# Layer-0 score bias moved from a PE seed matmul into the DVE row-maximum step

A Trainium2 kernel in raw Bass, reviewed for correctness before it was run.

## The reference

~~~python
import numpy as np
import jax
import jax.numpy as jnp
def _softmax(x, axis=-1):
    return jax.nn.softmax(x, axis=axis)
def _gelu(x):
    return jax.nn.gelu(x, approximate=True)
def _silu(x):
    return jax.nn.silu(x)
def _sigmoid(x):
    return jax.nn.sigmoid(x)
def _layernorm(x, axis=-1, eps=1e-05):
    m = jnp.mean(x, axis=axis, keepdims=True)
    v = jnp.var(x, axis=axis, keepdims=True)
    return (x - m) / jnp.sqrt(v + eps)
def _scatter_add(tgt, idx, src, axis=0):
    return tgt.at[idx].add(src)
def _segment_sum(src, seg, n):
    return jax.ops.segment_sum(src, seg, n)
kernel_name = 'mk_xattn_ffn_d2_seqx_r4_38396b'
def setup_inputs(seed: int=0):
    np.random.seed(seed)
    _w = jnp.asarray
    def _rec_inputs():
        import jax
        import jax.numpy as jnp
        _rk = jax.random.key(seed)
        x = -0.0002928 + 1 * jax.random.normal(jax.random.fold_in(_rk, 1), (64, 128, 256), jnp.float32)
        _lenS = 128 - jax.random.randint(jax.random.fold_in(_rk, 7), (64,), 0, max(1, 128 // 4) + 1, jnp.int32)
        _lenS2 = 128 - jax.random.randint(jax.random.fold_in(_rk, 8), (64,), 0, max(1, 128 // 4) + 1, jnp.int32)
        _ctx_1024P = jax.random.normal(jax.random.fold_in(_rk, 11), (64, 16, 256), jnp.float32)
        _ctx_1024c = jax.random.dirichlet(jax.random.fold_in(_rk, 511), 0.3 * jnp.ones((16,), jnp.float32), (64, 128))
        _ctx_1024t = jnp.einsum('bsk,bkd->bsd', _ctx_1024c, _ctx_1024P)
        _ctx_1024t = _ctx_1024t * jax.lax.rsqrt(jnp.mean(jnp.square(_ctx_1024t)) + 1e-12) * 0.953939
        ctx_1024 = -1.39393e-06 + 0.999914 * (_ctx_1024t + 0.3 * jax.random.normal(jax.random.fold_in(_rk, 611), (64, 128, 256), jnp.float32))
        _validS = jnp.arange(128)[None, :] < _lenS[:, None]
        _validS2 = jnp.arange(128)[None, :] < _lenS2[:, None]
        _causal = jnp.tril(jnp.ones((128, 128), dtype=bool))
        mask_Bx1xSxS2_if1 = jnp.where(jnp.ones((64, 1, 128, 128), dtype=bool), 1, 0).astype(jnp.int32)
        return (x, ctx_1024, _lenS2, mask_Bx1xSxS2_if1)
    x, ctx_1024, _lenS2, mask_Bx1xSxS2_if1 = _rec_inputs()
    def _L0_xattn_setup():
        import jax, jax.numpy as jnp
        import numpy as np
        D_MODEL = 256
        H = 16
        D_K = D_MODEL // H
        NEG_INF = -1000000000.0
        key = jax.random.key(seed)
        ks = jax.random.split(key, 12)
        B, S = (2, 512)
        scale = 1.0 / np.sqrt(D_MODEL)
        inp = {'q': jax.random.normal(ks[0], (B, S, D_MODEL), dtype=jnp.float32), 'k': jax.random.normal(ks[1], (B, S, D_MODEL), dtype=jnp.float32), 'v': jax.random.normal(ks[2], (B, S, D_MODEL), dtype=jnp.float32), 'mask': jnp.ones((B, 1, S, S), dtype=jnp.int32), 'w_q': jax.random.normal(ks[3], (D_MODEL, D_MODEL), dtype=jnp.float32) * scale, 'b_q': jnp.zeros((D_MODEL,), dtype=jnp.float32), 'w_k': jax.random.normal(ks[4], (D_MODEL, D_MODEL), dtype=jnp.float32) * scale, 'b_k': jnp.zeros((D_MODEL,), dtype=jnp.float32), 'w_v': jax.random.normal(ks[5], (D_MODEL, D_MODEL), dtype=jnp.float32) * scale, 'b_v': jnp.zeros((D_MODEL,), dtype=jnp.float32), 'w_o': jax.random.normal(ks[6], (D_MODEL, D_MODEL), dtype=jnp.float32) * scale, 'b_o': jnp.zeros((D_MODEL,), dtype=jnp.float32)}
        return inp
    _L0_xattn_all = _L0_xattn_setup()
    _L0_xattn_in = {k: v for k, v in _L0_xattn_all.items() if k in ('w_q', 'b_q', 'w_k', 'b_k', 'w_v', 'b_v', 'w_o', 'b_o')}
    del _L0_xattn_all
    def _L0_ffn_setup():
        import jax, jax.numpy as jnp
        import numpy as np
        EPS = 1e-05
        def _quantize(W):
            gamma = jnp.mean(jnp.abs(W))
            return jnp.clip(jnp.round(W / (gamma + EPS)), -1.0, 1.0)
        key = jax.random.key(seed)
        k_x, k_w1, k_b1, k_w2, k_b2 = jax.random.split(key, 5)
        n_embd = 256
        d_ff = 4 * n_embd
        B, S = (4, 1024)
        bound1 = 1.0 / np.sqrt(n_embd)
        bound2 = 1.0 / np.sqrt(d_ff)
        x = jax.random.normal(k_x, (B, S, n_embd), dtype=jnp.float32)
        W1 = jax.random.uniform(k_w1, (d_ff, n_embd), jnp.float32, -bound1, bound1)
        b1 = jax.random.uniform(k_b1, (d_ff,), jnp.float32, -bound1, bound1)
        W2 = jax.random.uniform(k_w2, (n_embd, d_ff), jnp.float32, -bound2, bound2)
        b2 = jax.random.uniform(k_b2, (n_embd,), jnp.float32, -bound2, bound2)
        return {'x': x, 'W1': W1, 'b1': b1, 'W2': W2, 'b2': b2}
    _L0_ffn_all = _L0_ffn_setup()
    _L0_ffn_in = {k: v for k, v in _L0_ffn_all.items() if k in ('W1', 'b1', 'W2', 'b2')}
    del _L0_ffn_all
    def _L1_xattn_setup():
        import jax, jax.numpy as jnp
        import numpy as np
        import math
        NEG = -1000000.0
        key = jax.random.key(seed)
        ks = jax.random.split(key, 8)
        B, S, D = (4, 512, 256)
        std = 1.0 / math.sqrt(D)
        return {'queries': jax.random.normal(ks[0], (B, S, D), jnp.float32), 'keys': jax.random.normal(ks[1], (B, S, D), jnp.float32), 'values': jax.random.normal(ks[2], (B, S, D), jnp.float32), 'valid_len': jax.random.randint(ks[3], (B,), 1, S, dtype=jnp.int64 if jax.config.jax_enable_x64 else jnp.int32), 'W_q': jax.random.normal(ks[4], (D, D), jnp.float32) * std, 'W_k': jax.random.normal(ks[5], (D, D), jnp.float32) * std, 'W_v': jax.random.normal(ks[6], (D, D), jnp.float32) * std, 'W_o': jax.random.normal(ks[7], (D, D), jnp.float32) * std}
    _L1_xattn_all = _L1_xattn_setup()
    _L1_xattn_in = {k: v for k, v in _L1_xattn_all.items() if k in ('W_q', 'W_k', 'W_v', 'W_o')}
    del _L1_xattn_all
    def _L1_ffn_setup():
        import jax, jax.numpy as jnp
        import numpy as np
        E = 8
        D = 256
        DO = 256
        R = 64
        H = 64
        B, T = (8, 512)
        key = jax.random.key(seed)
        ks = jax.random.split(key, 12)
        s = lambda k, shape, fan: jax.random.normal(k, shape, jnp.float32) / np.sqrt(fan)
        return {'x': jax.random.normal(ks[0], (B, T, D), jnp.float32), 'W_base': s(ks[1], (D, DO), D), 'b_base': jnp.zeros((DO,), jnp.float32), 'Wd1': s(ks[2], (E, D, H), D), 'bd1': jnp.zeros((E, H), jnp.float32), 'Wd2': s(ks[3], (E, H, D), H), 'bd2': jnp.zeros((E, D), jnp.float32), 'Wa_down': s(ks[4], (E, D, R), D), 'ba_down': jnp.zeros((E, R), jnp.float32), 'Wa_up': s(ks[5], (E, R, DO), R), 'ba_up': jnp.zeros((E, DO), jnp.float32)}
    _L1_ffn_all = _L1_ffn_setup()
    _L1_ffn_in = {k: v for k, v in _L1_ffn_all.items() if k in ('W_base', 'b_base', 'Wd1', 'bd1', 'Wd2', 'bd2', 'Wa_down', 'ba_down', 'Wa_up', 'ba_up')}
    del _L1_ffn_all
    return {'x': x, 'ctx_1024': ctx_1024, '_lenS2': _lenS2, 'mask_Bx1xSxS2_if1': mask_Bx1xSxS2_if1, 'L0_xattn_w_q': _L0_xattn_in['w_q'], 'L0_xattn_b_q': _L0_xattn_in['b_q'], 'L0_xattn_w_k': _L0_xattn_in['w_k'], 'L0_xattn_b_k': _L0_xattn_in['b_k'], 'L0_xattn_w_v': _L0_xattn_in['w_v'], 'L0_xattn_b_v': _L0_xattn_in['b_v'], 'L0_xattn_w_o': _L0_xattn_in['w_o'], 'L0_xattn_b_o': _L0_xattn_in['b_o'], 'L0_ffn_W1': _L0_ffn_in['W1'], 'L0_ffn_b1': _L0_ffn_in['b1'], 'L0_ffn_W2': _L0_ffn_in['W2'], 'L0_ffn_b2': _L0_ffn_in['b2'], 'L1_xattn_W_q': _L1_xattn_in['W_q'], 'L1_xattn_W_k': _L1_xattn_in['W_k'], 'L1_xattn_W_v': _L1_xattn_in['W_v'], 'L1_xattn_W_o': _L1_xattn_in['W_o'], 'L1_ffn_W_base': _L1_ffn_in['W_base'], 'L1_ffn_b_base': _L1_ffn_in['b_base'], 'L1_ffn_Wd1': _L1_ffn_in['Wd1'], 'L1_ffn_bd1': _L1_ffn_in['bd1'], 'L1_ffn_Wd2': _L1_ffn_in['Wd2'], 'L1_ffn_bd2': _L1_ffn_in['bd2'], 'L1_ffn_Wa_down': _L1_ffn_in['Wa_down'], 'L1_ffn_ba_down': _L1_ffn_in['ba_down'], 'L1_ffn_Wa_up': _L1_ffn_in['Wa_up'], 'L1_ffn_ba_up': _L1_ffn_in['ba_up']}
def reference(x, ctx_1024, _lenS2, mask_Bx1xSxS2_if1, L0_xattn_w_q, L0_xattn_b_q, L0_xattn_w_k, L0_xattn_b_k, L0_xattn_w_v, L0_xattn_b_v, L0_xattn_w_o, L0_xattn_b_o, L0_ffn_W1, L0_ffn_b1, L0_ffn_W2, L0_ffn_b2, L1_xattn_W_q, L1_xattn_W_k, L1_xattn_W_v, L1_xattn_W_o, L1_ffn_W_base, L1_ffn_b_base, L1_ffn_Wd1, L1_ffn_bd1, L1_ffn_Wd2, L1_ffn_bd2, L1_ffn_Wa_down, L1_ffn_ba_down, L1_ffn_Wa_up, L1_ffn_ba_up):
    import jax
    import jax.numpy as jnp
    def _L0_xattn_ref(q, k, v, mask, w_q, b_q, w_k, b_k, w_v, b_v, w_o, b_o):
        import jax, jax.numpy as jnp
        import numpy as np
        D_MODEL = 256
        H = 16
        D_K = D_MODEL // H
        NEG_INF = -1000000000.0
        B, S, _ = q.shape
        query = q @ w_q + b_q
        key_p = k @ w_k + b_k
        value = v @ w_v + b_v
        def split(x):
            return x.reshape(B, S, H, D_K).transpose(0, 2, 1, 3)
        query, key_p, value = (split(query), split(key_p), split(value))
        scores = jnp.einsum('bhqd,bhkd->bhqk', query, key_p) / jnp.sqrt(jnp.asarray(D_K, dtype=query.dtype))
        scores = jnp.where(mask == 0, NEG_INF, scores)
        attn = jax.nn.softmax(scores, axis=-1)
        out = jnp.einsum('bhqk,bhkd->bhqd', attn, value)
        out = out.transpose(0, 2, 1, 3).reshape(B, S, H * D_K)
        return out @ w_o + b_o
    def _L0_ffn_ref(x, W1, b1, W2, b2):
        import jax, jax.numpy as jnp
        import numpy as np
        EPS = 1e-05
        def _quantize(W):
            gamma = jnp.mean(jnp.abs(W))
            return jnp.clip(jnp.round(W / (gamma + EPS)), -1.0, 1.0)
        Wq1 = _quantize(W1)
        Wq2 = _quantize(W2)
        h = jax.nn.relu(jnp.einsum('bsd,fd->bsf', x, Wq1) + b1)
        out = jnp.einsum('bsf,df->bsd', h, Wq2) + b2
        return out
    def _L1_xattn_ref(queries, keys, values, valid_len, W_q, W_k, W_v, W_o):
        import jax, jax.numpy as jnp
        import numpy as np
        import math
        NEG = -1000000.0
        NUM_HEADS = 16
        B, S, D = queries.shape
        hd = D // NUM_HEADS
        def split_heads(x):
            return x.reshape(B, -1, NUM_HEADS, hd).transpose(0, 2, 1, 3)
        q = split_heads(queries @ W_q.T)
        k = split_heads(keys @ W_k.T)
        v = split_heads(values @ W_v.T)
        scale = 1.0 / math.sqrt(hd)
        scores = jnp.einsum('bhqd,bhkd->bhqk', q, k) * scale
        kpos = jnp.arange(scores.shape[-1])
        pad_mask = kpos[None, None, None, :] >= valid_len[:, None, None, None]
        scores = jnp.where(pad_mask, NEG, scores)
        attn = jax.nn.softmax(scores, axis=-1)
        out = jnp.einsum('bhqk,bhkd->bhqd', attn, v)
        out = out.transpose(0, 2, 1, 3).reshape(B, -1, D)
        return out @ W_o.T
    def _L1_ffn_ref(x, W_base, b_base, Wd1, bd1, Wd2, bd2, Wa_down, ba_down, Wa_up, ba_up):
        import jax, jax.numpy as jnp
        import numpy as np
        E = 8
        D = 256
        DO = 256
        R = 64
        H = 64
        B, T = (8, 512)
        base = jnp.einsum('btd,do->bto', x, W_base) + b_base
        h = jax.nn.relu(jnp.einsum('btd,edh->ebth', x, Wd1) + bd1[:, None, None, :])
        recon = jnp.einsum('ebth,ehd->ebtd', h, Wd2) + bd2[:, None, None, :]
        losses = jnp.mean((recon - x[None]) ** 2, axis=(2, 3))
        idx = jnp.argmin(losses, axis=0)
        a = jax.nn.relu(jnp.einsum('btd,bdr->btr', x, Wa_down[idx]) + ba_down[idx][:, None, :])
        adapter_out = jnp.einsum('btr,bro->bto', a, Wa_up[idx]) + ba_up[idx][:, None, :]
        return base + adapter_out
    x = x + _L0_xattn_ref(_layernorm(x, axis=-1), ctx_1024, ctx_1024, mask_Bx1xSxS2_if1, L0_xattn_w_q, L0_xattn_b_q, L0_xattn_w_k, L0_xattn_b_k, L0_xattn_w_v, L0_xattn_b_v, L0_xattn_w_o, L0_xattn_b_o)
    x = x + _L0_ffn_ref(_layernorm(x, axis=-1), L0_ffn_W1, L0_ffn_b1, L0_ffn_W2, L0_ffn_b2)
    x = x + _L1_xattn_ref(_layernorm(x, axis=-1), ctx_1024, ctx_1024, _lenS2, L1_xattn_W_q, L1_xattn_W_k, L1_xattn_W_v, L1_xattn_W_o)
    x = x + _L1_ffn_ref(_layernorm(x, axis=-1), L1_ffn_W_base, L1_ffn_b_base, L1_ffn_Wd1, L1_ffn_bd1, L1_ffn_Wd2, L1_ffn_bd2, L1_ffn_Wa_down, L1_ffn_ba_down, L1_ffn_Wa_up, L1_ffn_ba_up)
    return x
_drawn_inputs = setup_inputs
def setup_inputs(seed=0):
    import zlib
    import numpy as np
    out = dict(_drawn_inputs(seed))
    spreads = {'L0_xattn_b_q': (0.0, 0.423),
     'L0_xattn_b_k': (0.0, 2.0),
     'L0_xattn_b_v': (0.0, 0.1),
     'L0_xattn_b_o': (0.0, 0.1),
     'L1_ffn_b_base': (0.0, 2.0),
     'L1_ffn_bd1': (0.0, 0.8),
     'L1_ffn_bd2': (0.0, 0.8),
     'L1_ffn_ba_down': (0.0, 2.0),
     'L1_ffn_ba_up': (0.0, 2.0)}
    factors = {'L0_ffn_b1': 8.0,
     'L0_ffn_b2': 183.411,
     'L1_xattn_W_q': 8.0,
     'L1_xattn_W_k': 8.0,
     'L1_xattn_W_v': 8.0,
     'L1_xattn_W_o': 8.0,
     'L1_ffn_W_base': 8.0,
     'L1_ffn_Wd1': 8.0,
     'L1_ffn_Wd2': 8.0,
     'L1_ffn_Wa_down': 8.0,
     'L1_ffn_Wa_up': 8.0}
    for name, (base, spread) in spreads.items():
        noise = np.random.default_rng([zlib.crc32(name.encode()), seed]).standard_normal(out[name].shape)
        drawn = base * np.exp(spread * noise) if base else spread * noise
        out[name] = jnp.asarray(drawn.astype(out[name].dtype))
    for name, factor in factors.items():
        out[name] = (out[name] * factor).astype(out[name].dtype)
    return out
~~~

## The kernel before

This version passed the check below.

Parts that the change does not touch are left out, as marked.

~~~python
from contextlib import ExitStack
import numpy as np
import concourse.bass as bass
from concourse import mybir
F32 = mybir.dt.float32
F16 = mybir.dt.float16
BF16 = mybir.dt.bfloat16
I32 = mybir.dt.int32
U32 = mybir.dt.uint32
ALU = mybir.AluOpType
ACT = mybir.ActivationFunctionType
AX = mybir.AxisListType
RADD = bass.bass_isa.ReduceOp.add
P = 128
B = 64
D = 256
KD = D // P
H = 16
HD = D // H
F = 1024
KF = F // P
E = 8
R = 64
PB = 2
NP = B // PB
T = PB * P
AW = KD * R + D + 1
QUADS = 4 * PB
UNITS = 2 * PB
PAIRS = H // 2
UH = H // 2
ROWS = 4 * HD + 3
MASK_ROW = 4 * HD
EPS = 1e-5
ROUND = 1.5 * 2.0 ** 23
SCALE = 0.25
NEG = -1e30
BIG16 = 65504.0
M_DOWN = 2.0 ** -15
M_UP = -32768.0
NX = 6
NC = 4
NR = 3
XN = (1, 0, 1, 0)
BODY = 16
FIRST = -20
END = BODY * (NP - 1) + 84
DENSE = ("T2", "mT11", "rec2", "rec3", "O0", "rec4", "rec5", "q1", "rec6", "rec7", "v0", "T1", "mT00", "F1_0", "loss",
         "F1_1", "k0", "F1_2", "k1", "mT01", "F1_3", "T0", "O1", "down", "cnt", "q0", "up", "mT10", "T3", "F2",
         "hd0", "hd1", "v1", "rec0", "rec1")
def at(t, o):
    p, rest = divmod(t - o, BODY)
    return (p,) if rest == 0 and 0 <= p < NP else ()
def ring(l, p):
    return (2 * p + 5 * l) % NR
class Signal:
    def __init__(self, sem, per=1):
        self.sem, self.per, self.known = sem, per, {}
    def done(self, eng, p, n=None):
        if p < 0:
            return
        value = p * self.per + (self.per if n is None else n + 1)
        if self.known.get(eng, 0) < value:
            self.known[eng] = value
            eng.wait_ge(self.sem, value)
def build(nc, x, lens, mask, mask_t, wq0, bq0, wk0, bk0, wv0, bv0, wo0, bo0, w1t, b1, w2t, b2,
          wq1, wk1, wv1, wo1, w_base, wd1, bd1, wd2, bd2, adapters, ctx_in, out):
    with ExitStack() as ctx:
        def sb(name, shape, dt):
            return ctx.enter_context(nc.sbuf_tensor(name, shape, dt))
        def pb(name):
            return ctx.enter_context(nc.psum_tensor(name, [P, 512], F32))
        def sem(name):
            return ctx.enter_context(nc.semaphore(name))
        def signal(name, per=1):
            return Signal(sem(name), per)
        def dram(name, shape, dt):
            return nc.dram_tensor(name, shape, dt, kind="Internal").ap()
# ... lines 79 to 96 left out
        ident16 = sb("ident16", [P, P], F16)
        identb = sb("identb", [P, P], BF16)
        onesb = sb("onesb", [P, P], BF16)
        ones = sb("ones", [P, 1], F32)
        sel = sb("sel", [P, 2, 2 * HD], F32)
        mhalf = sb("mhalf", [P, PB], F32)
        kpos = sb("kpos", [B, P], F32)
        lens_c = sb("lens_c", [B, 1], I32)
        lens_r = sb("lens_r", [P, B], I32)
        len_f = sb("len_f", [B, 1], F32)
        len_k = sb("len_k", [B, 1], F32)
        lenpos = sb("lenpos", [P, B], F32)
        len_rows = sb("len_rows", [B, P], F16)
        const_rows = sb("const_rows", [1, 3, T], F16)
        gam = sb("gam", [P, 8], F32)
        xr = sb("xr", [P, NX, PB, D], F32)
        ctxT = sb("ctxT", [P, NC, KD * T], F32)
        xn = sb("xn", [P, 2, PB, D], F32)
        xT0 = sb("xT0", [P, KD, T], F32)
        xs16 = sb("xs16", [P, 2, KD, T], F16)
        xT2 = sb("xT2", [P, KD, T], F32)
        xT3 = sb("xT3", [P, 2, KD, T], F32)
        stats = sb("stats", [P, 4, PB, 6], F32)
        mv = sb("mv", [P, 4, PB, 2], F32)
        veps = sb("veps", [P, 4, PB], F32)
        rstd = sb("rstd", [P, 4, PB], F32)
        mq_ld = sb("mq_ld", [P, PB, P], I32)
        mt_ld = sb("mt_ld", [P, PB, P], I32)
        mqf = sb("mqf", [P, PB, P], F32)
        mtb = sb("mtb", [P, PB, P], BF16)
        allc = sb("allc", [P, PB], F32)
        anyc = sb("anyc", [P, PB], F32)
        anyb = sb("anyb", [P, T], BF16)
        bias0 = sb("bias0", [P, 2, PB, P], BF16)
        keep = sb("keep", [P, 2, PB, P], F32)
        packed = [[sb(f"packed{l}{j}", [P, 2, KD, T], F16) for j in range(2)] for l in range(2)]
        qs = sb("qs", [P, NR, H, T], F16)
        ks = sb("ks", [P, NR, H, T], F16)
        v2 = [sb(f"v2_{l}", [P, PB, PAIRS, 3, HD], F32) for l in range(2)]
        mx = sb("mx", [P, 2, PB, H], F32)
        m16 = sb("m16", [P, 2, PB, 2, H], F16)
        mrows = sb("mrows", [2 * H, 2, PB, P], F16)
        pT = sb("pT", [P, 4, 512], F32)
        rden = sb("rden", [P, 2, T], F32)
        attT = sb("attT", [P, 2, PB, 2, P], F32)
        work = sb("work", [P, 2, 2, T], F32)
        hhl = sb("hhl", [P, 2, KF, T], F16)
        hd = sb("hd", [P, E // 2, T], F32)
        dif = sb("dif", [P, 2, 2, KD, T], F32)
        acc = sb("acc", [P, E, PB], F32)
        lneg = sb("lneg", [1, PB, E], F32)
        lmax = sb("lmax", [1, PB, 8], F32)
        lidx = sb("lidx", [1, PB, 8], U32)
        adapter = sb("adapter", [P, PB, AW], F32)
        aT = sb("aT", [R + 2, T], F32)
        w1_ld = dif[:].rearrange("p a s k t -> p (a s k t)")
        w2_ld = hhl[:].rearrange("p a k t -> p (a k t)").bitcast(F32)
        bq_ld = work[0:65, 0, 0]
        bq_rest = work[0:65, 0, 1]
        bq_part = xs16[0:65, 0, 0].bitcast(BF16)
        S = pb("psS")
        X = pb("psX")
        V = pb("psV")
        DB = [pb(f"psD{k}") for k in range(5)]
# ... lines 161 to 169 left out
        cnt_ready = signal("cnt_ready")
        s_ready = [signal(f"s_ready{l}", QUADS) for l in range(2)]
        st_ready = [signal(f"st_ready{l}", QUADS) for l in range(2)]
        mT_ready = [signal(f"mT_ready{l}", PB) for l in range(2)]
# ... lines 174 to 192 left out
        a_relu = signal("a_relu", PB)
        max_done = [signal(f"max_done{l}", QUADS) for l in range(2)]
        m_high = [signal(f"m_high{l}", PB) for l in range(2)]
        m_low = [signal(f"m_low{l}", PB) for l in range(2)]
# ... lines 197 to 217 left out
        any_col = signal("any_col")
        bias_ready = signal("bias_ready", PB)
        veps_ready = [signal(f"veps_ready{s}") for s in range(4)]
        pow_done = [signal(f"pow_done{s}") for s in range(4)]
# ... lines 222 to 240 left out
        STACK = 16 * 9
# ... lines 242 to 245 left out
        def rows(w):
            return w.rearrange("(k p) n -> p k n", p=P)
        def col(b):
            return b.rearrange("(k p) -> p k", p=P)
        def everywhere(b):
            return b.rearrange("(a n) -> a n", a=1).to_broadcast([P, D])
        EARLY = [(wk[0][:], rows(wk0)), (bks[:], col(bk0)), (wq[0][:], rows(wq0)), (bob[:], everywhere(bo0)),
                 (wv[0][:], rows(wv0)), (bvb[:], everywhere(bv0))]
        EARLY += [(bq_ld[32 * k:32 * k + 1], bq0.rearrange("(a n) -> a n", a=1)) for k in range(3)]
        LATE = [(wo[0][:], rows(wo0)), (b2b[:], everywhere(b2)), (b1s[:], col(b1)), (wk[1][:], rows(wk1)),
# ... lines 256 to 262 left out
        def _(sp):
# ... lines 264 to 281 left out
            def stack(l, j, p):
# ... lines 283 to 294 left out
                if j:
                    if l:
                        src = len_dram[PB * p:PB * p + PB].rearrange("(o b) t -> o (b t)", o=1)
                    else:
                        src = const_dram[0:1]
                    sp.dma_start(dst[MASK_ROW:MASK_ROW + 1], src.unsqueeze(1).to_broadcast([1, H, T]))\
                        .then_inc(stacked[l][p % 2], 16)
            def maxima(l, p, b):
                mT_copied[l].done(sp, p, b)
                for n in range(2):
                    sp.dma_start(qs[MASK_ROW + 1 + n:MASK_ROW + 2 + n, ring(l, p), :, b * P:b * P + P],
                                 mrows[H * n:H * n + H, l, b]).then_inc(m_landed[l], 16)
            def gather(p):
# ... lines 308 to 318 left out
            load(0)
            with nc.allow_non_contiguous_dma(reason="biases, one or a few for each partition, once"):
                sp.wait_ge(bq_zero, 1)
                for dst, src in EARLY:
                    sp.dma_start(dst, src).then_inc(w_early, 16)
                sp.dma_start(lens_c[:], lens.rearrange("(n a) -> n a", a=1)).then_inc(len_loaded, 16)
                sp.dma_start(lens_r[:], lens.rearrange("(a n) -> a n", a=1).to_broadcast([P, B])).then_inc(len_loaded, 16)
                sp.dma_start(w1_ld.rearrange("p (k f) -> p k f", k=KD), rows(w1t)).then_inc(ffn_w_loaded, 16)
                sp.dma_start(w2_ld.rearrange("p (k d) -> p k d", k=KF), rows(w2t)).then_inc(ffn_w_loaded, 16)
# ... lines 328 to 334 left out
                for n in range(NR):
                    sp.dma_start(qs[MASK_ROW:MASK_ROW + 1, n], const_dram[1:2].unsqueeze(1).to_broadcast([1, H, T]))\
                        .then_inc(rows_loaded, 16)
                    for k in range(2):
                        sp.dma_start(ks[MASK_ROW + 1 + k:MASK_ROW + 2 + k, n],
                                     const_dram[2:3].unsqueeze(1).to_broadcast([1, H, T])).then_inc(rows_loaded, 16)
            for t in range(FIRST, END):
                for p in at(t, -14):
# ... lines 343 to 369 left out
        @block.gpsimd
        def _(pool):
            nc.gpsimd.memset(work[0:65, 0, 0], 0.0).then_inc(bq_zero, 1)
            nc.gpsimd.memset(ident[:], 0.0).then_inc(consts_set, 1)
            nc.gpsimd.memset(sel[:], 0.0).then_inc(consts_set, 1)
            nc.gpsimd.memset(ones[:], 1.0).then_inc(consts_ready, 1)
            nc.gpsimd.memset(onesb[:], 1.0).then_inc(consts_ready, 1)
            nc.gpsimd.memset(mhalf[:], -0.5).then_inc(consts_ready, 1)
            nc.gpsimd.iota(kpos[:], pattern=[[1, P]], base=0, channel_multiplier=0,
                           allow_small_or_imprecise_dtypes=True).then_inc(consts_ready, 1)
            pool.wait_ge(consts_set, 2)
            nc.gpsimd.affine_select(out=ident[:], in_=ident[:], compare_op=ALU.not_equal, fill=1.0,
                                    base=0, pattern=[[-1, P]], channel_multiplier=1).then_inc(consts_set, 1)
            nc.gpsimd.memset(sel[:, 0, 0:HD], 1.0).then_inc(consts_ready, 1)
            nc.gpsimd.memset(sel[:, 1, HD:2 * HD], 1.0).then_inc(consts_ready, 1)
            pool.wait_ge(consts_set, 3)
            nc.gpsimd.tensor_copy(ident16[:], ident[:]).then_inc(consts_ready, 1)
            nc.gpsimd.tensor_copy(identb[:], ident[:]).then_inc(consts_ready, 1)
            pool.wait_ge(consts_ready, 8)
            def mask_parts(p):
                pool.wait_ge(mask_loaded[p % 2], 32 * (p // 2 + 1))
                all_col.done(pool, p - 1)
                bias_ready.done(pool, p - 1)
                nc.gpsimd.tensor_scalar(mqf[:], mq_ld[:], 0.0, None, ALU.is_equal).then_inc(mask_q.sem, 1)
                cnt_ready.done(pool, p - 1)
                keep_ready.done(pool, p - 1)
                nc.gpsimd.tensor_scalar(mtb[:], mt_ld[:], 0.0, None, ALU.is_equal).then_inc(mask_k.sem, 1)
            def mask_bias(p):
                all_col.done(pool, p)
                mask_q.done(pool, p)
                s_ready[0].done(pool, p - 2)
                for b in range(PB):
                    nc.gpsimd.tensor_scalar(bias0[:, p % 2, b], mqf[:, b], allc[:, b:b + 1], NEG, ALU.subtract,
                                            ALU.mult).then_inc(bias_ready.sem, 1)
            def rstd_of(s, p):
                moments[s].done(pool, p)
                pow_done[s].done(pool, p - 1)
                nc.gpsimd.tensor_scalar(veps[:, s], mv[:, s, :, 1], EPS, None, ALU.add).then_inc(veps_ready[s].sem, 1)
                veps_ready[s].done(pool, p)
                normed[s].done(pool, p - 1)
                nc.gpsimd.tensor_tensor(rstd[:, s], veps[:, s], mhalf[:], ALU.pow).then_inc(pow_done[s].sem, 1)
                pow_done[s].done(pool, p)
                if s == 0:
                    all_col.done(pool, p)
                    rstd_ready[0].done(pool, p - 1)
                    nc.gpsimd.tensor_scalar(anyc[:], allc[:], -1.0, 1.0, ALU.mult, ALU.add).then_inc(any_col.sem, 1)
                    any_col.done(pool, p)
                    nc.gpsimd.tensor_tensor(rstd[:, s], rstd[:, s], anyc[:], ALU.mult).then_inc(rstd_ready[s].sem, 1)
                    rstd_ready[s].done(pool, p)
                if s == 2:
                    nc.gpsimd.tensor_tensor(rstd[:, s], rstd[:, s], lenpos[:, PB * p:PB * p + PB], ALU.mult)\
                        .then_inc(rstd_ready[s].sem, 1)
                    rstd_ready[s].done(pool, p)
            def normalise(s, p):
                if s in (0, 1):
                    T_ready[s + 2].done(pool, p - 3)
                    T_ready[s].done(pool, p - 1)
                else:
                    T_ready[s - 2].done(pool, min(p + 2, NP - 1))
                    T_ready[s].done(pool, p - 1)
                for b in range(PB):
                    nc.gpsimd.tensor_scalar(xn[:, XN[s], b], xr[:, p % NX, b], mv[:, s, b, 0:1], rstd[:, s, b:b + 1],
                                            ALU.subtract, ALU.mult).then_inc(normed[s].sem, 1)
            def add_bias(n, p):
                normed[n].done(pool, p)
                nc.gpsimd.tensor_tensor(xr[:, p % NX], xr[:, p % NX],
                                        (b2b if n else bob)[:].unsqueeze(1).to_broadcast([P, PB, D]),
                                        ALU.add).then_inc(bias_added[n].sem, 1)
            def apply_mask(p, j):
                exp_done[0].done(pool, p, j)
                keep_ready.done(pool, p)
                blk = pT[:, j % 4].rearrange("p (a t) -> p a t", a=4)
                nc.gpsimd.tensor_tensor(blk, blk, keep[:, p % 2, j // 4].unsqueeze(1).to_broadcast([P, 4, P]),
                                        ALU.mult).then_inc(masked.sem, 1)
            for t in range(FIRST, END):
# ... lines 445 to 611 left out
        def _(dve):
            def quantise(n):
# ... lines 614 to 617 left out
                if step == 0:
                    dve.wait_ge(gamma_sum, w + 1)
                    nc.vector.tensor_scalar(gam[:, 4 + w:5 + w], gam[:, 2 + w:3 + w], 1.0 / (F * D), EPS, ALU.mult,
                                            ALU.add).then_inc(quant, 1)
                elif step == 1:
                    nc.vector.reciprocal(gam[:, 6 + w:7 + w], gam[:, 4 + w:5 + w]).then_inc(quant, 1)
                elif step == 2:
                    nc.vector.tensor_scalar(ld, ld, gam[:, 6 + w:7 + w], ROUND, ALU.mult, ALU.add).then_inc(quant, 1)
                elif step == 3:
                    nc.vector.tensor_scalar(ld, ld, ROUND, 1.0, ALU.subtract, ALU.min).then_inc(quant, 1)
                else:
                    nc.vector.tensor_scalar(dst[:].rearrange("p k n -> p (k n)"), ld, -1.0, None, ALU.max)\
                        .then_inc(quant, 1)
            def statistics(s, p):
# ... lines 632 to 644 left out
            def any_of(p):
                mask_q.done(dve, p)
                any_col.done(dve, p - 1)
                bias_ready.done(dve, p - 1)
                nc.vector.tensor_reduce(allc[:], mqf[:], AX.X, ALU.min).then_inc(all_col.sem, 1)
            def any_rows(p):
                cnt_ready.done(dve, p)
# ... lines 652 to 654 left out
                masked.done(dve, p - 2)
                nc.vector.scalar_tensor_tensor(out=keep[:, p % 2].rearrange("p b t -> p (b t)"), in0=src, scalar=P - 0.5,
                                               in1=mtb[:].rearrange("p b t -> p (b t)"), op0=ALU.is_gt,
                                               op1=ALU.is_ge).then_inc(keep_ready.sem, 1)
            def low(l, j, p):
                (k_high if j else q_high)[l].done(dve, p)
                src = bank[f"{'qk'[j]}{l}"]
                sig = (k_low if j else q_low)[l]
                if l == 0 and j:
                    for m in range(KD):
                        ins = nc.vector.scalar_tensor_tensor(out=packed[l][j][:, 1, m], in0=src[:, m * T:m * T + T],
                                                             scalar=bks[:, m:m + 1], in1=packed[l][j][:, 0, m],
                                                             op0=ALU.add, op1=ALU.subtract)
                    ins.then_inc(sig.sem, 1)
                else:
                    nc.vector.tensor_tensor(packed[l][j][:, 1].rearrange("p m t -> p (m t)"), src[:],
                                            packed[l][j][:, 0].rearrange("p m t -> p (m t)"), ALU.subtract)\
                        .then_inc(sig.sem, 1)
            def values0(p):
                v_ready[0].done(dve, p)
                mix_ready[0].done(dve, p - 1)
                for b in range(PB):
                    ins = nc.vector.tensor_tensor(v2[0][:, b, :, 0:3:2, :],
                                                  bank["v0"][:, b * D:b * D + D].rearrange("p (a s d) -> p a s d", a=PAIRS, s=2),
                                                  bvb[:].rearrange("p (a s d) -> p a s d", a=PAIRS, s=2), ALU.add)
                ins.then_inc(v0_copied.sem, 1)
            def maximum(l, p, j):
                b, half, s = j // 4, j % 4 // 2, j % 2
                s_ready[l].done(dve, p, j)
                m_low[l].done(dve, p - 1, b)
                nc.vector.reduce_max(mx[:, l, b, half * UH + s:half * UH + s + UH - 1:2],
                                     S[:].rearrange("p (a t) -> p a t", a=4), AX.X).then_inc(max_done[l].sem, 1)
            def split_max(l, p, b):
                max_done[l].done(dve, p, 4 * b + 3)
                mT_ready[l].done(dve, p - 1, b)
                nc.vector.tensor_scalar(m16[:, l, b, 0], mx[:, l, b], M_DOWN, None, ALU.mult).then_inc(m_high[l].sem, 1)
                m_high[l].done(dve, p, b)
                nc.vector.scalar_tensor_tensor(out=m16[:, l, b, 1], in0=mx[:, l, b], scalar=M_DOWN, in1=m16[:, l, b, 0],
                                               op0=ALU.mult, op1=ALU.subtract).then_inc(m_low[l].sem, 1)
            def scale_out(l, p, b):
                mix_ready[l].done(dve, p, 2 * b + 1)
                if b:
                    scaled[l].done(dve, p, 0)
                else:
                    scaled[l].done(dve, p - 1)
                nc.vector.reciprocal(rden[:, l], V[:, T:2 * T]).then_inc(recip_done[l].sem, 1)
                recip_done[l].done(dve, p, b)
                o_ready[l].done(dve, p - 1)
                nc.vector.tensor_tensor(attT[:, l, b].rearrange("p h t -> p (h t)"), V[:, 0:T], rden[:, l], ALU.mult)\
                    .then_inc(scaled[l].sem, 1)
            def add_att(l, p):
                o_ready[l].done(dve, p)
                if l == 0:
                    bias_added[0].done(dve, p)
                normed[2 * l].done(dve, p)
                blk = xr[:, p % NX].rearrange("p b d -> p (b d)")
                nc.vector.tensor_tensor(blk, bank[f"O{l}"][:], blk, ALU.add).then_inc(att_added[l].sem, 1)
            def x_lows(p):
                xT_copied[1].done(dve, p)
                nc.vector.tensor_tensor(xs16[:, 1].rearrange("p k t -> p (k t)"), bank["T1"][:],
                                        xs16[:, 0].rearrange("p k t -> p (k t)"), ALU.subtract).then_inc(x_low.sem, 1)
            def h_lows(p, j):
# ... lines 717 to 719 left out
            def add_ffn(p):
                f2_ready.done(dve, p)
                bias_added[1].done(dve, p)
                blk = xr[:, p % NX].rearrange("p b d -> p (b d)")
                nc.vector.tensor_tensor(blk, bank["F2"][:], blk, ALU.add).then_inc(ffn_added.sem, 1)
            def differences(p, m):
                rec_ready.done(dve, p, m)
# ... lines 727 to 730 left out
                for s in range(2):
                    for k in range(KD):
                        nc.vector.scalar_tensor_tensor(
                            out=dif[:, m % 2, s, k], in0=bank[f"rec{2 * m + s}"][:, k * T:k * T + T],
                            scalar=bd2s[:, 2 * m + s, k:k + 1], in1=xT3[:, p % 2, k], op0=ALU.add,
                            op1=ALU.subtract).then_inc(diffed.sem, 1)
            def choose(p):
# ... lines 738 to 743 left out
                for b in range(PB):
                    nc.vector.max(lmax[:, b], lneg[:, b]).then_inc(best_loss.sem, 1)
                if p:
                    dve.wait_ge(gathered, 16 * PB * p)
# ... lines 748 to 750 left out
            def add_up(p):
                up_ready.done(dve, p)
                blk = xr[:, p % NX].rearrange("p b d -> p (b d)")
                nc.vector.tensor_tensor(blk, bank["up"][:], blk, ALU.add).then_inc(y_ready.sem, 1)
            for k, value in enumerate((0.0, BIG16, M_UP)):
                nc.vector.memset(const_rows[:, k], value).then_inc(rows_set, 1)
# ... lines 757 to 779 left out
            for t in range(FIRST, END):
# ... lines 781 to 830 left out
                if t == 0:
                    dve.wait_ge(ffn_w_loaded, 32)
                    for w, ld in enumerate((w1_ld, w2_ld)):
                        nc.vector.tensor_reduce(gam[:, w:w + 1], ld, AX.X, ALU.add, apply_absolute_value=True)\
                            .then_inc(gamma_part, 1)
                if 2 <= t < 12:
                    quantise(t - 2)
                if t == 12:
                    dve.wait_ge(quant, 10)
        @block.tensor
        def _(pe):
            holder = {}
            def claim(place, consumer, p, n=None):
                if place in holder:
                    last, pair, event = holder[place]
                    last.done(pe, pair, event)
                holder[place] = (consumer, p, n)
            def dense(name, consumer, p, n=None):
                claim(DENSE.index(name) % 5, consumer, p, n)
                return bank[name]
            def turn(s, p):
                dst = dense(f"T{s}", x_low if s == 1 else xT_copied[s], p)
                normed[s].done(pe, p)
                for k in range(KD):
                    for b in range(PB):
                        ins = nc.tensor.transpose(dst[:, k * T + b * P:k * T + b * P + P],
                                                  xn[:, XN[s], b, k * P:k * P + P], ident[:])
                ins.then_inc(T_ready[s].sem, 1)
            def count(p):
                dst = dense("cnt", keep_ready, p)
                mask_k.done(pe, p)
                nc.tensor.matmul(dst[:, 0:T], onesb[:], mtb[:].rearrange("p b t -> p (b t)"), start=True, stop=True)\
                    .then_inc(cnt_ready.sem, 1)
            def keys(l, p):
                dst = dense(f"k{l}", k_low[l], p)
                pe.wait_ge(ctx_loaded[p % 2], 16 * (p // 2 + 1))
                for m in range(KD):
                    for k in range(KD):
                        ins = nc.tensor.matmul(dst[:, m * T:m * T + T], wk[l][:, k, m * P:m * P + P],
                                               ctxT[:, p % NC, k * T:k * T + T], start=(k == 0), stop=(k == KD - 1))
                ins.then_inc(k_ready[l].sem, 1)
            def queries(l, p):
                dst = dense(f"q{l}", q_low[l], p)
                xT_copied[2 * l].done(pe, p)
                src = (xT2 if l else xT0)
                if l == 0:
                    any_row.done(pe, p)
                for m in range(KD):
                    for k in range(KD):
                        ins = nc.tensor.matmul(dst[:, m * T:m * T + T], wq[l][:, k, m * P:m * P + P], src[:, k],
                                               start=(k == 0), stop=(l == 1 and k == KD - 1))
                    if l == 0:
                        ins = nc.tensor.matmul(dst[:, m * T:m * T + T], bqr[:, m * P:m * P + P], anyb[0:65],
                                               start=False, stop=True)
                ins.then_inc(q_ready[l].sem, 1)
            def values(l, p):
                dst = dense(f"v{l}", v1_copied if l else v0_copied, p)
                for b in range(PB):
                    for k in range(KD):
                        ins = nc.tensor.matmul(dst[:, b * D:b * D + D], ctxT[:, p % NC, k * T + b * P:k * T + b * P + P],
                                               wv[l][:, k], start=(k == 0), stop=(k == KD - 1))
                ins.then_inc(v_ready[l].sem, 1)
            def scores(l, p, j):
                b, half, s, r = j // 4, j % 4 // 2, j % 2, ring(l, p)
                claim("S", max_done[l], p, j)
                if j == 0:
                    pe.wait_ge(stacked[l][p % 2], STACK * (p // 2 + 1))
                t0 = b * P
                if l == 0:
                    bias_ready.done(pe, p, b)
                    nc.tensor.matmul(S[:].rearrange("p (a t) -> p a t", a=4), identb[:],
                                     bias0[:, p % 2, b].unsqueeze(1).to_broadcast([P, 4, P]), start=True, stop=False)
                for a in range(4):
                    h = half * UH + 2 * a + s
                    ins = nc.tensor.matmul(S[:, a * P:a * P + P], qs[0:MASK_ROW + l, r, h, t0:t0 + P],
                                           ks[0:MASK_ROW + l, r, h, t0:t0 + P], start=(l == 1),
                                           stop=(l == 1 or a == 3))
                ins.then_inc(s_ready[l].sem, 1)
            def turn_max(l, p, b):
                dst = dense(f"mT{l}{b}", mT_copied[l], p, b)
                m_low[l].done(pe, p, b)
                nc.tensor.matmul(dst[0:2 * H, 0:P], m16[:, l, b].rearrange("p n h -> p (n h)"), ident16[:],
                                 start=True, stop=True).then_inc(mT_ready[l].sem, 1)
            def scores_t(l, p, j):
                b, half, s, r = j // 4, j % 4 // 2, j % 2, ring(l, p)
                claim("X", exp_done[l], p, j)
                if j % 4 == 0:
                    pe.wait_ge(m_landed[l], 32 * (PB * p + b + 1))
                t0 = b * P
                for a in range(4):
                    h = half * UH + 2 * a + s
                    ins = nc.tensor.matmul(X[:, a * P:a * P + P], ks[0:ROWS, r, h, t0:t0 + P],
                                           qs[0:ROWS, r, h, t0:t0 + P], start=True, stop=True)
                ins.then_inc(st_ready[l].sem, 1)
            def mix(l, p, u):
                b, half = u // 2, u % 2
                if half == 0:
                    claim("V", scaled[l], p, b)
                if u == 0:
                    (v1_copied if l else v0_copied).done(pe, p)
                (exp_done[1] if l else masked).done(pe, p, 2 * u + 1)
                for part in range(2):
                    for s in range(2):
                        for a in range(4):
                            w = sel[:, s]
                            if part == 0:
                                w = v2[l][:, b, 4 * half + a, s:s + 2].rearrange("p s d -> p (s d)")
                            ins = nc.tensor.matmul(
                                V[32 * a:32 * a + 32, (2 * part + half) * P:(2 * part + half) * P + P], w,
                                pT[:, (2 * u + s) % 4, a * P:a * P + P], start=(s == 0), stop=(s == 1))
                ins.then_inc(mix_ready[l].sem, 1)
            def output(l, p):
                dst = dense(f"O{l}", att_added[l], p)
                scaled[l].done(pe, p)
                for b in range(PB):
                    for k in range(KD):
                        ins = nc.tensor.matmul(dst[:, b * D:b * D + D], attT[:, l, b, k], wo[l][:, k],
                                               start=(k == 0), stop=(k == KD - 1))
                ins.then_inc(o_ready[l].sem, 1)
            def ffn_up(p, j):
                dst = dense(f"F1_{j}", h_relu, p, 2 * j + 1)
                x_low.done(pe, p)
                for m in range(2):
                    f0 = (2 * j + m) * P
                    for n in range(2 * KD):
                        k, part = n // 2, n % 2
                        ins = nc.tensor.matmul(dst[:, m * T:m * T + T], w1q[:, k, f0:f0 + P], xs16[:, part, k],
                                               start=(n == 0), stop=(n == 2 * KD - 1))
                ins.then_inc(f1_ready.sem, 1)
            def ffn_down(p, b):
                dst = dense("F2", ffn_added, p) if b == 0 else bank["F2"]
                h_low.done(pe, p)
                for n in range(2 * KF):
                    ins = nc.tensor.matmul(dst[:, b * D:b * D + D], hhl[:, n % 2, n // 2, b * P:b * P + P],
                                           w2q[:, n // 2], start=(n == 0), stop=(n == 2 * KF - 1))
                if b:
                    ins.then_inc(f2_ready.sem, 1)
            def hidden(p, j):
                dst = dense(f"hd{j}", hd_relu, p, 2 * j + 1)
                xT_copied[3].done(pe, p)
                for m in range(2):
                    e0 = 2 * (2 * j + m)
                    for k in range(KD):
                        ins = nc.tensor.matmul(dst[:, m * T:m * T + T], wd1s[:, k, e0:e0 + 2].rearrange("p e r -> p (e r)"),
                                               xT3[:, p % 2, k], start=(k == 0), stop=(k == KD - 1))
                ins.then_inc(hd_ready.sem, 1)
            def reconstruct(p, m):
                dst = [dense(f"rec{2 * m + s}", diffed, p, 4 * m + 2 * s + 1) for s in range(2)]
                hd_relu.done(pe, p, m)
                for k in range(KD):
                    for s in range(2):
                        half = slice(R * s, R * s + R)
                        ins = nc.tensor.matmul(dst[s][:, k * T:k * T + T], wd2s[half, m, k * P:k * P + P], hd[half, m],
                                               start=True, stop=True)
                ins.then_inc(rec_ready.sem, 1)
            def losses(p):
                dst = dense("loss", loss_out, p)
                squared.done(pe, p)
                nc.tensor.matmul(dst[0:1, 0:E * PB], ones[:], acc[:].rearrange("p e b -> p (e b)"), start=True, stop=True)\
                    .then_inc(loss_ready.sem, 1)
            def down(p):
                dst = dense("down", a_relu, p)
                pe.wait_ge(gathered, 16 * PB * (p + 1))
                for b in range(PB):
                    for k in range(KD):
                        ins = nc.tensor.matmul(dst[0:R, b * P:b * P + P], adapter[:, b, k * R:k * R + R],
                                               xT3[:, p % 2, k, b * P:b * P + P], start=(k == 0), stop=(k == KD - 1))
                ins.then_inc(down_ready.sem, 1)
            def up(p):
                dst = dense("up", y_ready, p)
                a_relu.done(pe, p)
                for b in range(PB):
                    for k in range(KD):
                        nc.tensor.matmul(dst[:, b * D:b * D + D], xT3[:, p % 2, k, b * P:b * P + P], wb[:, k],
                                         start=(k == 0), stop=False)
                    ins = nc.tensor.matmul(dst[:, b * D:b * D + D], aT[:, b * P:b * P + P],
                                           adapter[0:R + 2, b, KD * R:KD * R + D], start=False, stop=True)
                ins.then_inc(up_ready.sem, 1)
            pe.wait_ge(w_early, 16 * len(EARLY))
            pe.wait_ge(consts_ready, 8)
            pe.wait_ge(bq_steps, 9)
            for t in range(FIRST, END):
                if t == 0:
                    pe.wait_ge(w_late, 16 * len(LATE))
                    pe.wait_ge(rows_loaded, 16 * 3 * NR)
                    pe.wait_ge(dve_set, 3)
                if t == 21:
                    pe.wait_ge(quant, 10)
                for l in range(2):
                    for j in range(QUADS):
# ... lines 1021 to 1078 left out
_ARGS = [
# ... lines 1080 to 1087 left out
_TRANSPOSED = {"w1t", "w2t", "wq1", "wk1", "wv1", "wo1"}
# ... lines 1089 to 1100 left out
def kernel(**inputs):
# ... lines 1102 to 1105 left out
    for name, key in _ARGS:
# ... lines 1107 to 1111 left out
        args.append(nc.dram_tensor(f"in_{name}", a.shape, mybir.dt.from_np(a.dtype), kind="ExternalInput").ap())
# ... lines 1113 to 1115 left out
    args.append(nc.dram_tensor("in_adapters", a.shape, F32, kind="ExternalInput").ap())
    a = lay_out_ctx(np.asarray(inputs["ctx_1024"]))
    arrays["in_ctx"] = a
    args.append(nc.dram_tensor("in_ctx", a.shape, F32, kind="ExternalInput").ap())
    y = nc.dram_tensor("out_y", (B, P, D), F32, kind="ExternalOutput").ap()
# ... lines 1121 to 1125 left out
~~~

## The change

Layer 0 used to seed the score bank S with the mask bias through an identity matmul, then accumulate four head products on top of it. The change drops that matmul, so each quad costs PE only its four head products. The bias is kept in fp32 in SBUF and added while the row maximum is taken, with one fused add-and-max `tensor_tensor_reduce` per head that writes its maximum straight into `mx`. Recycling of `bias0` now follows the DVE reads instead of the PE reads.

~~~diff
--- before.py
+++ after.py
@@ -126,9 +126,10 @@
         mtb = sb("mtb", [P, PB, P], BF16)
         allc = sb("allc", [P, PB], F32)
         anyc = sb("anyc", [P, PB], F32)
         anyb = sb("anyb", [P, T], BF16)
-        bias0 = sb("bias0", [P, 2, PB, P], BF16)
+        bias0 = sb("bias0", [P, 2, PB, P], F32)
+        dump = sb("dump", [P, P], F32)
         keep = sb("keep", [P, 2, PB, P], F32)
         packed = [[sb(f"packed{l}{j}", [P, 2, KD, T], F16) for j in range(2)] for l in range(2)]
         qs = sb("qs", [P, NR, H, T], F16)
         ks = sb("ks", [P, NR, H, T], F16)
@@ -396,9 +397,9 @@
                 nc.gpsimd.tensor_scalar(mtb[:], mt_ld[:], 0.0, None, ALU.is_equal).then_inc(mask_k.sem, 1)
             def mask_bias(p):
                 all_col.done(pool, p)
                 mask_q.done(pool, p)
-                s_ready[0].done(pool, p - 2)
+                max_done[0].done(pool, p - 2)
                 for b in range(PB):
                     nc.gpsimd.tensor_scalar(bias0[:, p % 2, b], mqf[:, b], allc[:, b:b + 1], NEG, ALU.subtract,
                                             ALU.mult).then_inc(bias_ready.sem, 1)
             def rstd_of(s, p):
@@ -681,10 +682,21 @@
             def maximum(l, p, j):
                 b, half, s = j // 4, j % 4 // 2, j % 2
                 s_ready[l].done(dve, p, j)
                 m_low[l].done(dve, p - 1, b)
-                nc.vector.reduce_max(mx[:, l, b, half * UH + s:half * UH + s + UH - 1:2],
-                                     S[:].rearrange("p (a t) -> p a t", a=4), AX.X).then_inc(max_done[l].sem, 1)
+                if l:
+                    nc.vector.reduce_max(mx[:, l, b, half * UH + s:half * UH + s + UH - 1:2],
+                                         S[:].rearrange("p (a t) -> p a t", a=4), AX.X).then_inc(max_done[l].sem, 1)
+                    return
+                bias_ready.done(dve, p, b)
+                if p or j:
+                    max_done[0].done(dve, p, j - 1)
+                for a in range(4):
+                    h = half * UH + s + 2 * a
+                    ins = nc.vector.tensor_tensor_reduce(
+                        out=dump[:], in0=S[:, a * P:a * P + P], in1=bias0[:, p % 2, b], scale=1.0, scalar=-3e38,
+                        op0=ALU.add, op1=ALU.max, accum_out=mx[:, l, b, h:h + 1])
+                ins.then_inc(max_done[l].sem, 1)
             def split_max(l, p, b):
                 max_done[l].done(dve, p, 4 * b + 3)
                 mT_ready[l].done(dve, p - 1, b)
                 nc.vector.tensor_scalar(m16[:, l, b, 0], mx[:, l, b], M_DOWN, None, ALU.mult).then_inc(m_high[l].sem, 1)
@@ -895,17 +907,12 @@
                 claim("S", max_done[l], p, j)
                 if j == 0:
                     pe.wait_ge(stacked[l][p % 2], STACK * (p // 2 + 1))
                 t0 = b * P
-                if l == 0:
-                    bias_ready.done(pe, p, b)
-                    nc.tensor.matmul(S[:].rearrange("p (a t) -> p a t", a=4), identb[:],
-                                     bias0[:, p % 2, b].unsqueeze(1).to_broadcast([P, 4, P]), start=True, stop=False)
                 for a in range(4):
                     h = half * UH + 2 * a + s
                     ins = nc.tensor.matmul(S[:, a * P:a * P + P], qs[0:MASK_ROW + l, r, h, t0:t0 + P],
-                                           ks[0:MASK_ROW + l, r, h, t0:t0 + P], start=(l == 1),
-                                           stop=(l == 1 or a == 3))
+                                           ks[0:MASK_ROW + l, r, h, t0:t0 + P], start=True, stop=True)
                 ins.then_inc(s_ready[l].sem, 1)
             def turn_max(l, p, b):
                 dst = dense(f"mT{l}{b}", mT_copied[l], p, b)
                 m_low[l].done(pe, p, b)
~~~

## The check

The check is the build for the chip, then a run in the instruction-level simulator with its race detector on. The run must end, and the outputs must be finite and agree with the reference within bounds. The ways it can end:

A. it passes
B. a data race: two accesses to the same memory (SBUF, PSUM or DRAM) that nothing orders, a PSUM bank conflict among them
C. a semaphore race: a wait that different increments can meet, or an increment or clear that is not ordered with a wait and can change what the wait sees
D. deadlock or hang: instructions wait on each other for ever, whether the build finds the cycle, the simulator stops, or the run times out
E. NaN or inf turns up in an output or on the way
F. wrong values: finite, but they differ from the reference by more than the check allows
G. a read of memory that was never written or still holds another tile's data, or an access out of bounds
H. the build refuses the kernel: no space, an operand or instruction that the hardware rules do not allow, or a check of the builder such as low-precision accumulation
I. the chip stops the program with an error

## The review, before the run

**`dump` (least trusted).** It is one `[P, P]` fp32 tile, and every fused instruction writes all of it through `out=dump[:]`. No one reads it, so only write-after-write matters.

Between quads the order is explicit: `if p or j: max_done[0].done(dve, p, j - 1)`. For j = 0 the awaited value is 8p, and otherwise 8p + j. Each is the count reached by the previous quad's last instruction.

Inside a quad nothing orders the writes. The loop `for a in range(4)` issues four instructions that all write the same 512 bytes per partition. Only the last carries `then_inc`, and there is no wait between them. That leaves three unordered overlapping pairs per quad, 24 per trip, starting at p = 0, j = 0.

The surrounding code does not treat DVE program order as enough:
- `scale_out` waits on DVE's own `scaled` before rewriting `rden`.
- `maximum` waits on DVE's own `m_low` before rewriting `mx`.
- `split_max` waits on DVE's own `max_done`.

The visible multi-instruction groups signalled only on the last (`values0`, `low`) write disjoint slices. They show that a final increment covers the earlier instructions, not that overlapping writes are allowed. The Trainium skill's VectorE page says the drain between DVE ops is not a data-visibility fence. A `[P, 4, P]` dump indexed by `a` would match the existing cross-quad wait; the `[P, P]` tile does not. The values would still be right, so only the race detector would object.

**`bias0`.** Pool writes slot p%2 after `max_done[0].done(pool, p - 2)`, which is all eight quads of the pair that last read the slot. DVE reads after `bias_ready.done(dve, p, b)`. Two increments per pair match PB = 2. Safe.

**S bank.** PE reclaims it through `claim("S", max_done[l], p, j)`. The increment sits on the fourth reduce, so all four reads precede it. The four matmuls write disjoint 128-column ranges with `start=True, stop=True`, as layer 1 already did. Clearing written-bits for the bank harms nothing, since no range accumulates later. Safe.

**`mx`.** `h = half * UH + s + 2 * a` gives the same columns as the old strided slice. No two quads share a column. `split_max` waits for event 4b+3. Rewrites wait on `m_low` of the previous pair. Safe.

**Counts.** There is still one `max_done` increment per quad and eight per pair. `s_ready` keeps its increment on the last matmul. `consts_ready` still reaches 8 although the layer-0 scores no longer use `identb`.

**Deadlock.** DVE already depended on the bias through `s_ready`, so its new wait adds no cycle. Pool now needs the last maximum of pair p-2 instead of its last scores. Earlier maxima were already required by the S claims, and pairs are 16 slots apart. The schedule is partly hidden, but a cycle is unlikely.

**Operands and space.** S is the only PSUM input and `bias0` is in SBUF. All operands are fp32 and start at partition 0. The tiles grow by 1024 + 512 bytes per partition. A rough total, with hidden weights estimated, is near 191 KiB against about 208 KiB usable. The fused op with add/max is new here, which leaves a small risk of refusal.

**Numerics.** The mask is all ones, so `(mqf - allc) * NEG` is minus zero and scores are unchanged. With masked keys, -1e30 plus a score is finite and above the -3e38 seed. The maximum is only a softmax stabiliser. `dump` is never read, so no NaN can come from it.

The remaining doubt is whether the detector accepts overlapping writes from one in-order engine. The own-engine waits throughout the kernel, and the new one across quads, suggest it does not.

A 26%, B 61%, C 1%, D 2%, E 1%, F 2%, G 1%, H 5%, I 1%
Forecast: B.

## The result

The version failed with a data race.

~~~text
RaceCondition: Single-core race (core 0)
WRITE(dump) without proper synchronization with prior op WRITE(dump) which is DVE instruction #30, but this WRITE is only synchronized with DVE instructions through #29.
Prior Instruction I-9882 : DVE TENSOR_TENSOR_REDUCE_ADD_MAX wait:S[bias_ready]>=1 out=[dt.float32@dump_set:[[128, 128], [1, 128]], dt.float32@mx_set:[[64, 128], [1, 1]]] in=[dt.float32@psS_set:[[512, 128], [1, 128]], dt.float32@bias0_set:[[512, 128], [1, 128]], -300000000000000000000000000000000000000, 1] isa_opcode=174 verify=True op_name=TENSOR_TENSOR_REDUCE_ADD_MAX rd1_en=True subdim=0 shape=CustomDveShape.TTSS imm2=0.0 row=1 perf_max=0 stateful=False 
Current Instruction I-9883 : DVE TENSOR_TENSOR_REDUCE_ADD_MAX out=[dt.float32@dump_set:[[128, 128], [1, 128]], dt.float32@mx_set+2:[[64, 128], [1, 1]]] in=[dt.float32@psS_set+128:[[512, 128], [1, 128]], dt.float32@bias0_set:[[512, 128], [1, 128]], -300000000000000000000000000000000000000, 1] isa_opcode=174 verify=True op_name=TENSOR_TENSOR_REDUCE_ADD_MAX rd1_en=True subdim=0 shape=CustomDveShape.TTSS imm2=0.0 row=1 perf_max=0 stateful=False 
~~~

## The repair

A later version passed the same check. Against the failing version:

~~~diff
--- before.py
+++ after.py
@@ -122,19 +122,19 @@
         rstd = sb("rstd", [P, 4, PB], F32)
         mq_ld = sb("mq_ld", [P, PB, P], I32)
         mt_ld = sb("mt_ld", [P, PB, P], I32)
         mqf = sb("mqf", [P, PB, P], F32)
         mtb = sb("mtb", [P, PB, P], BF16)
         allc = sb("allc", [P, PB], F32)
         anyc = sb("anyc", [P, PB], F32)
         anyb = sb("anyb", [P, T], BF16)
         bias0 = sb("bias0", [P, 2, PB, P], F32)
-        dump = sb("dump", [P, P], F32)
+        dump = sb("dump", [P, 4, P], BF16)
         keep = sb("keep", [P, 2, PB, P], F32)
         packed = [[sb(f"packed{l}{j}", [P, 2, KD, T], F16) for j in range(2)] for l in range(2)]
         qs = sb("qs", [P, NR, H, T], F16)
         ks = sb("ks", [P, NR, H, T], F16)
         v2 = [sb(f"v2_{l}", [P, PB, PAIRS, 3, HD], F32) for l in range(2)]
         mx = sb("mx", [P, 2, PB, H], F32)
         m16 = sb("m16", [P, 2, PB, 2, H], F16)
         mrows = sb("mrows", [2 * H, 2, PB, P], F16)
         pT = sb("pT", [P, 4, 512], F32)
@@ -687,19 +687,19 @@
                     nc.vector.reduce_max(mx[:, l, b, half * UH + s:half * UH + s + UH - 1:2],
                                          S[:].rearrange("p (a t) -> p a t", a=4), AX.X).then_inc(max_done[l].sem, 1)
                     return
                 bias_ready.done(dve, p, b)
                 if p or j:
                     max_done[0].done(dve, p, j - 1)
                 for a in range(4):
                     h = half * UH + s + 2 * a
                     ins = nc.vector.tensor_tensor_reduce(
-                        out=dump[:], in0=S[:, a * P:a * P + P], in1=bias0[:, p % 2, b], scale=1.0, scalar=-3e38,
+                        out=dump[:, a], in0=S[:, a * P:a * P + P], in1=bias0[:, p % 2, b], scale=1.0, scalar=-3e38,
                         op0=ALU.add, op1=ALU.max, accum_out=mx[:, l, b, h:h + 1])
                 ins.then_inc(max_done[l].sem, 1)
             def split_max(l, p, b):
                 max_done[l].done(dve, p, 4 * b + 3)
                 mT_ready[l].done(dve, p - 1, b)
                 nc.vector.tensor_scalar(m16[:, l, b, 0], mx[:, l, b], M_DOWN, None, ALU.mult).then_inc(m_high[l].sem, 1)
                 m_high[l].done(dve, p, b)
                 nc.vector.scalar_tensor_tensor(out=m16[:, l, b, 1], in0=mx[:, l, b], scalar=M_DOWN, in1=m16[:, l, b, 0],
                                                op0=ALU.mult, op1=ALU.subtract).then_inc(m_low[l].sem, 1)
~~~

## Which parts matter

Each of these was run through the same check:

- only the part of the repair at lines 131 to 131 (from `dump = sb("dump", [P, P], F32)`) of the failing version: was refused by the build ("AssertionError: custom_op TENSOR_TENSOR_REDUCE_ADD_MAX: free size mismatch: AP[0] has 128 elements per partition, AP[1] has 512 elements per partition /   line 1129, in kernel: build(nc, *args, y) /   line 612, in build: @block.vector")
- only the part of the repair at lines 696 to 696 (from `out=dump[:], in0=S[:, a * P:a * P + P], in1=bias0[:, p % 2, b], scale=`) of the failing version: was refused by the build ("AssertionError: custom_op TENSOR_TENSOR_REDUCE_ADD_MAX: free size mismatch: AP[0] has 128 elements per partition, AP[1] has 1 elements per partition /   line 1129, in kernel: build(nc, *args, y) /   line 612, in build: @block.vector")

## Why

**The fault.** `dump = sb("dump", [P, P], F32)` is one tile of 128 fp32 elements per partition, written by four instructions in a row that nothing orders. They come from `for a in range(4)` in `maximum`. Each has `out=dump[:]`, the whole tile, and only the last carries a semaphore increment, `ins.then_inc(max_done[l].sem, 1)`. No wait stands inside the loop.

**Which instructions.** The tool's two instructions can be placed from their operands:
- I-9882 waits on `bias_ready` >= 1. `done` computes `p * self.per + n + 1` with per = PB = 2, and that is 1 only for p = 0, b = 0.
- I-9882 writes `mx` at offset 0 and reads `psS_set` at offset 0, so h = 0, j = 0 and a = 0.
- I-9883 writes `mx_set+2` and reads `psS_set+128`. That is h = 2, so a = 1 of the same quad.

This is the first pair of writes in the first layer-0 quad. Both outputs are printed as `dump_set:[[128, 128], [1, 128]]`, with no offset in either, so they cover the same bytes.

The second write is "only synchronized with DVE instructions through #29", and the first write is #30. No semaphore has told DVE that #30 finished, because #30 increments none. Issue order on DVE is not accepted by the detector as an order between overlapping writes.

The wait added by the change, `max_done[0].done(dve, p, j - 1)`, orders one quad after another. It is skipped at p = 0, j = 0, and in any quad it stands before the loop, so it cannot separate the four instructions.

The `mx` outputs of the four are separate columns, so they do not conflict.

**The repair.** Two lines work together:
- `dump = sb("dump", [P, 4, P], BF16)` gives four slices.
- `out=dump[:, a]` sends each instruction to its own slice.

The four writes of a quad then touch different bytes. The next quad's writes to the same slices come after the existing `max_done` wait. That wait follows the last of the four instructions, and the passing run shows that the detector takes it as covering the earlier three.

The repair removes the overlap itself and does not hide it.

**Neither line stands alone.** With only the new tile, `dump[:]` has 512 elements against inputs of 128, and the build refuses it. With only the new index, `dump[:, a]` on a `[P, P]` tile is one element against 128, and the build refuses that too. Both refusals come from sizes, so they show that shape and index must change together.

**The bf16 dtype** does nothing for the race by the code. At four slices it costs 1024 bytes per partition where fp32 would cost 2048. An fp32 `[P, 4, P]` tile was not run, so whether it would also fit and pass is open.

**What is not settled.** One report is printed. How many other pairs it would have flagged is not shown, and neither are the failing version's output values.

## On a chip

By the code, the objection to the overlap is the checker's: `dump` was added by this change, no line reads it, and the maxima go to separate columns of `mx`, so the order in which the four writes land cannot alter a result. The Trainium skill's VectorE page measures stale reads between consecutive DVE ops without a semaphore, but it gives no measurement of two overlapping writes, and no chip run is shown.

## The review in hindsight

The deciding step was "Inside a quad nothing orders the writes", joined to the observation that "Only the last carries `then_inc`". The review then separated the existing groups that write disjoint slices from this one, where all four outputs coincide. That comparison kept `values0` and `low` from serving as a false reassurance. It named p = 0, j = 0 as the starting point, where the operands in the message place the report, and its suggested `[P, 4, P]` dump indexed by `a` is the form the repair took.

Two small flaws remain. "three unordered overlapping pairs per quad, 24 per trip" counts neighbours only: four writes to one tile make six unordered pairs, 48 over eight quads. And the measurements on the page it cited for the drain are of a read after a write, so for two writes they were an analogy. The closer support was the wait that the change itself puts between quads before `dump` is rewritten; the older same-engine waits that the review listed guard a write after a read, such as `scaled` before `rden` is rewritten, or a read after a write, such as `max_done` in `split_max`.

## What to carry to other kernels

When one instruction is split into several, list every output of each piece, including an output that nobody reads. If two pieces write the same bytes and only the last raises a semaphore, the race detector can report the overlap, as here, even though one engine issues them all. Check that each piece has its own slice, and that a wait guards reuse by the next group. For the DVE instructions here the wait on the last piece's semaphore passed the check; it does not simply carry over to DMAs, where by the Trainium skill's DMA page completion is not FIFO per issuing engine. Change the tile's shape and the output's index together, because for this op the build compares element counts per partition.
